# A change to a kernel

A Trainium2 kernel in Tile. Each change is traced through the code before it is run; then its result is given, and at the end why.

## The inputs

The reference program's inputs, by name, type and shape:

~~~text
L0_attn_x: float32 [8, 1024, 256]
L0_attn_Wg: float32 [384, 256]
L0_attn_Wi: float32 [384, 256]
L0_attn_conv_w: float32 [384, 1, 4]
L0_attn_conv_b: float32 [384]
L0_attn_lru_Wi: float32 [384, 384]
L0_attn_lru_bi: float32 [384]
L0_attn_lru_Wg: float32 [384, 384]
L0_attn_lru_bg: float32 [384]
L0_attn_lam: float32 [384]
L0_attn_Wo: float32 [256, 384]
L0_ffn_W_r: float32 [256, 256]
L0_ffn_W_k: float32 [256, 256]
L0_ffn_W_v: float32 [256, 256]
L0_ffn_mu_r: float32 [256]
L0_ffn_mu_k: float32 [256]
~~~

## The kernel

This version passes the check below. Parts that the changes do not touch are left out, as marked.

~~~python
from contextlib import ExitStack
import concourse.bass as bass
import concourse.tile as tile
from concourse import mybir
from concourse._compat import with_exitstack
from concourse.masks import make_identity
F32 = mybir.dt.float32
AF = mybir.ActivationFunctionType
ALU = mybir.AluOpType
P = 128
NT = 512
BLOCK = 32
X0 = BLOCK
K = 4
LN_EPS = 1e-5
BETA_EPS = 1e-6
HC = 3
DC = 2
COL_CONV_W = 0
COL_CONV_B = COL_CONV_W + K * HC
COL_BI = COL_CONV_B + HC
COL_BG = COL_BI + HC
COL_LAM = COL_BG + HC
COL_MU_R = COL_LAM + HC
COL_MU_K = COL_MU_R + DC
# ... lines 26 to 221 stand in the diff
def kernel_body(
    ctx: ExitStack,
    tc: tile.TileContext,
    x: bass.AP,
    params: bass.AP,
    w_g: bass.AP,
    w_i: bass.AP,
    lru_wi: bass.AP,
    lru_wg: bass.AP,
    w_o: bass.AP,
    w_r: bass.AP,
    w_k: bass.AP,
    w_v: bass.AP,
    out: bass.AP,
):
    nc = tc.nc
    B, S, D = x.shape
    TT = S // P
    HALVES = [slice(h * NT, (h + 1) * NT) for h in range(2)]
    assert S == 2 * NT
    const = ctx.enter_context(tc.tile_pool(name="const", bufs=1))
    psum = ctx.enter_context(tc.tile_pool(name="psum", bufs=1, space=bass.MemoryType.PSUM))
    def fixed(name, shape, dtype=F32):
        return const.tile([P] + shape, dtype, tag=name, name=name)
    par = fixed("par", [COLS])
    half_b = fixed("half_b", [2 * HC])
    mu_rest = fixed("mu_rest", [2 * DC])
    ident = fixed("ident", [P])
    ln_eps = fixed("ln_eps", [1])
    beta_eps = fixed("beta_eps", [1])
    xt = fixed("xt", [TT, D])
    sides = [fixed(f"side{n}", [TT, D]) for n in range(2)]
    mvs = [fixed(f"mv{n}", [TT, nc.vector.BN_AGGR_DIM]) for n in range(3)]
    st = fixed("st", [TT, nc.vector.BN_STATS_DIM])
    stds = [fixed(f"std{n}", [TT]) for n in range(2)]
    xnT = fixed("xnT", [DC, X0 + S])
    mixes = {"k": fixed("xk", [DC, S]), "r": fixed("xr", [DC, S])}
# ... lines 259 to 262 left out
    xsum = fixed("xsum", [4, NT])
    ysum = fixed("ysum", [4, NT])
    r_parts = [fixed(f"rsum{n}", [NT]) for n in range(3)]
    def sums_for(which, s):
        if which == "r":
            own = list(r_parts)
        else:
            home = {"x": xsum, "y": ysum, "v": xsum, "k": sides[s % 2], "o": tr}[which]
            home = home if which in "xyv" else home.rearrange("p a b -> p (a b)")
            own = [home[:, i, :] if which in "xyv" else home[:, i * NT : (i + 1) * NT] for i in range(4)]
        if which in "kr":
            own = [own[0], mixes[which][:, 0, HALVES[1]], own[1], own[2]]
        return own
    def halves_for(which, s):
        if which == "x":
            return lambda c, h: xnT[:, c, X0 + h * NT : X0 + (h + 1) * NT]
# ... lines 279 to 282 left out
    def key_home(s):
        home = ysum.rearrange("p a b -> p (a b)") if s < B - 1 else xt.rearrange("p t d -> p (t d)")
        return home.rearrange("p (c s) -> p c s", s=S)
    fives = [fixed(f"five{n}", [NT]) for n in range(3)]
    banks = [psum.tile([P, NT], F32, tag=f"bank{n}", name=f"bank{n}") for n in range(8)]
    warm = fives[0].bitcast(mybir.dt.bfloat16)[:, 0:NT]
    free = list(range(8))
    five_next = [0]
    def take():
        return free.pop(0)
    def give(b):
        free.append(b)
    def column(c):
        return par[:, c : c + 1]
    def load_weight(engine, name, src):
        family, first = ROWS[name]
        engine.dma_start(families[family][:, :, first * P : first * P + src.shape[2]], src)
# ... lines 300 to 317 left out
    ROWS = {"i": ("u", 0), "g": ("u", HC), "lg": ("l", 0), "li": ("l", HC), **{n: (n, 0) for n in "krvo"}}
    families = {
        "u": fixed("w_u", [DC, 2 * HC * P]),
        "l": fixed("w_l", [HC, 2 * HC * P]),
        **{n: fixed(f"w_{n}", [DC, D]) for n in "krv"},
        "o": fixed("w_o", [HC, D]),
    }
    sums = {n: fixed(f"sum_{n}", [4, HC if n in "ul" else 1, P]) for n in families}
    def block(family, row, c):
        return families[family][:, c, row * P : (row + 1) * P]
    def rows_of(pair, apart):
        return (pair, pair + HC) if apart else (2 * pair, 2 * pair + 1)
    def halve(name):
        nc.gpsimd.tensor_scalar(families[name], families[name], 0.5, None, ALU.mult)
    def weight_sums(family, apart=False):
        order = "p c (r n m) -> p c r n m" if apart else "p c (n r m) -> p c r n m"
        pairs = families[family].rearrange(order, r=2, m=P)
        s = sums[family]
# ... lines 336 to 340 left out
    def product(b, weight, tokens, start=False):
        nc.tensor.matmul(banks[b], weight, tokens, start=start, stop=True, skip_group_check=True)
    def product_by_token(b, weight, tokens, start=False):
        for j in range(4):
            p = slice(j * P, (j + 1) * P)
            nc.tensor.matmul(
                banks[b][:, p],
# ... lines 348 to 351 left out
                skip_group_check=True,
# ... lines 353 to 359 left out
    era = ["early"]
    def at(t, f, *args, of=""):
        shown = args[1:] if f.__code__.co_varnames[:1] == ("s",) else args
        shown = ["LR"[a.start // NT] if isinstance(a, slice) else str(a) for a in shown]
        name = " ".join([of or era[0], f.__name__, *shown]).strip()
        if name in places:
            t = base[0] + places[name]
        steps.append((t, len(steps), f, args, name))
    def pe(f, *args, length=1):
        steps.append((clock[0], len(steps), f, args, ""))
        clock[0] += length
    def now():
        return clock[0]
    class Group:
        def __init__(self, name, family, pair, rows, chunk, tsum, out, third=None, by_token=False, finish=True):
# ... lines 375 to 378 left out
            self.name, self.family, self.pair, self.chunk, self.tsum = name, family, pair, chunk, tsum
            self.out, self.third = out, third
            self.bank = {}
        def at(self, t, f, *args):
            at(t, f, *args, of=self.name)
        def step(self, n):
            T, chunk, third = self.tsum, self.chunk, self.third
            S = [sums[self.family][:, i, self.pair, :] for i in range(4)]
            def A(r, c):
                return block(self.family, self.rows[r], c)
            bank = self.bank
            extra = 1 if third else 0
            def into(key, lhsT, rhs, new=False):
                if new:
                    bank[key] = take()
                self.product(bank[key], lhsT, rhs, start=new)
            def seed():
                bank["B"] = take()
                nc.scalar.copy(banks[bank["B"]], banks[bank["A"]])
            def five():
                self.five = fives[five_next[0] % 3]
                five_next[0] += 1
                nc.scalar.copy(self.five, banks[bank["C"]])
            def fork_c():
                nc.vector.tensor_tensor(banks[bank["C"]], banks[bank["B"]], self.five, ALU.add)
            def fork_d():
                if third:
                    bank["D"] = take()
                    self.d = self.view(banks[bank["D"]])
                else:
                    self.d = self.out(1, 1, None, self.view(self.five))
                nc.vector.tensor_tensor(
                    self.d, self.view(banks[bank["B"]]), self.view(self.five), ALU.add
                )
            def late():
                self.out(1, 1, self.d, self.d)
            def evict(key, r, h):
                self.out(r, h, self.view(banks[bank[key]]))
                give(bank[key])
            t = now()
            if n == 1:
                pe(into, "A", A(0, 0), chunk(0, 0), True)
                pe(into, "C", S[0], T[0], True)
                self.at(t + 1.1, seed)
                self.at(t + 2.1, five)
            elif n == 2:
                pe(into, "A", A(0, 1), chunk(1, 0))
# ... lines 426 to 429 left out
                self.at(now() + 0.1, fork_c)
            elif n == 3:
                pe(into, "B", S[2], T[1])
                pe(into, "C", S[3], chunk(1, 1))
                if third:
                    pe(into, "C", A(0, 2), third(1))
                self.at(t + 1.1, fork_d)
                self.at(now() + 0.1, evict, "C", 0, 1)
                if self.finish:
                    self.at(t + 2.0, late)
            elif n == 4:
                pe(into, "B", A(1, 1), T[3])
                if third:
                    pe(into, "B", A(1, 2), third(0))
                self.at(now() + 0.1, evict, "B", 1, 0)
            else:
                pe(into, "D", A(1, 2), third(1))
                self.at(now() + 0.1, evict, "D", 1, 1)
    def plain(name, family, pair, chunk, chunks, out):
        def one(r, h):
            b = held[r, h] = take()
            for c in range(chunks):
                product(b, block(family, 2 * pair + r, c), chunk(c, h), start=(c == 0))
        def evict(r, h):
            b = held.pop((r, h))
            out(r, h, banks[b])
            give(b)
        held = {}
        for h in range(2):
# ... lines 459 to 464 stand in the diff
            m = (2 * gi + r) % HC
            if 2 * gi + r < HC:
                dst = u[:, m, K - 1 + h * NT : K - 1 + (h + 1) * NT]
                if src is not None and spare is None:
                    nc.scalar.copy(dst, src)
            else:
                dst = g[:, m, HALVES[h]]
                if src is not None:
                    nc.scalar.activation(dst, src, AF.Gelu)
            return dst
        return place
    def l_out(row, h, src):
        m = row % HC
        dst, b = (tr, HC) if row < HC else (ti, 0)
        nc.scalar.activation(
            dst[:, m, HALVES[h]], src, AF.Tanh, bias=half_b[:, b + m : b + m + 1], scale=0.5
        )
# ... lines 482 to 493 left out
    def l_group(s, gi):
        rows = rows_of(gi, s == B - 1)
        return Group(
            f"{'own ' if s == B - 1 else ''}l{gi}",
# ... lines 498 to 505 left out
    def k_group(s):
        ka = key_home(s)
        done = [0, 0]
        def place(r, h, src, spare=None):
            dst = ka[:, r, HALVES[h]]
            if src is not None:
                nc.scalar.activation(dst, src, AF.Relu)
# ... lines 513 to 515 left out
            return dst
        return Group("k", "k", 0, (0, 1), halves_for("k", s), sums_for("k", s), place)
    def quadrant(s, r, h):
        return sides[s % 2][:, 4 * h : 4 * h + 4, r * P : (r + 1) * P]
    def r_group(s):
        def place(r, h, src, spare=None):
            dst = quadrant(s, r, h)
            if src is not None:
                nc.scalar.activation(dst, src, AF.Tanh, scale=0.5)
            return dst
# ... lines 526 to 545 left out
    def load(s, t, n):
        nc.sync.dma_start(
            xt[:, t : t + n, :],
            x[s, t * P : (t + n) * P, :].rearrange("(t p) d -> p t d", p=P),
        )
    def load_for_squares(s):
        n = P // BLOCK
        for i in range(n):
            rows = x[s, i * S // n : (i + 1) * S // n, :].rearrange("(t c) d -> c t d", c=BLOCK)
            nc.sync.dma_start(xt[i * BLOCK : (i + 1) * BLOCK], rows)
    def stats(s, t, n):
        for a in range(t, t + n):
            nc.vector.bn_stats(st[:, a, :], xt[:, a, :])
        for a in range(t, t + n):
            nc.vector.bn_aggr(mvs[s % 3][:, a, :], st[:, a, :])
    def deviation(s, t=0, n=TT):
        nc.scalar.activation(
            stds[s % 2][:, t : t + n], mvs[s % 3][:, t : t + n, 1], AF.Sqrt, bias=ln_eps
        )
    def inverse(s, t, n):
        r, m = stds[s % 2][:, t : t + n], mvs[s % 3][:, t : t + n, 0]
        nc.vector.reciprocal(r, r)
        nc.vector.scalar_tensor_tensor(m, m, -1.0, r, ALU.mult, ALU.mult)
    def normalize(s, t, n, engine=None):
        for a in range(t, t + n):
            xa = xt[:, a, :]
            r, m = stds[s % 2][:, a : a + 1], mvs[s % 3][:, a, 0:1]
            if engine is nc.vector:
                nc.vector.tensor_scalar(xa, xa, r, m, ALU.mult, ALU.add)
            else:
                nc.scalar.activation(xa, xa, AF.Identity, bias=m, scale=r)
    def transposes(s, c, h):
        b = take()
        for t in range(4):
            nc.tensor.matmul(
                banks[b][:, t * P : (t + 1) * P],
                xt[:, 4 * h + t, c * P : (c + 1) * P],
                ident,
                is_transpose=True,
                start=(t == 0),
                stop=True,
                skip_group_check=True,
            )
        tbank[s, c, h] = b
    tbank = {}
    def put_transposed(s, c, h, engine=None):
        b = tbank.pop((s, c, h))
        dst = xnT[:, c, X0 + h * NT : X0 + (h + 1) * NT]
        if engine is nc.vector:
            nc.vector.tensor_copy(dst, banks[b])
        else:
            nc.scalar.copy(dst, banks[b])
        give(b)
    def squares(s, t):
        src = xt[:, t : t + 4, :].rearrange("p t (k e) -> p t k e", e=BLOCK)
        dst = turned_home()[:, :, t : t + 4, :].rearrange("p k t e -> p t k e")
# ... lines 602 to 605 left out
    def spread(s, i, j):
        n = P // BLOCK
        src = turned_home()[i * BLOCK : (i + 1) * BLOCK].rearrange("c (k j) t e -> c k j (t e)", k=DC)[:, :, j]
        dst = xnT[j * BLOCK : (j + 1) * BLOCK, :, X0 + i * S // n : X0 + (i + 1) * S // n]
        nc.sync.dma_start(dst, src)
    def token_sum(s, which, i):
        dst, half = sums_for(which, s), halves_for(which, s)
# ... lines 613 to 619 left out
    def token_sums(t, s, which):
        for i in range(4):
            at(t + i / 10, token_sum, s, which, i)
    MU = {"k": COL_MU_K, "r": COL_MU_R}
    def mix_before(which, c):
# ... lines 625 to 628 left out
    def mix(which, c):
        dst = mixes[which][:, c, :]
# ... lines 631 to 633 left out
    def by_token(w, lhs, t, chunks, b=None):
        if b is None:
            b = take()
        for j in range(2):
            for c in chunks:
                nc.tensor.matmul(
# ... lines 640 to 644 left out
                    skip_group_check=True,
# ... lines 646 to 652 left out
    def value(s, t):
        b = token_bank.pop(("v", t))
        o = sides[s % 2][:, t : t + 2, :]
        nc.vector.scalar_tensor_tensor(o, o, 1.0, two_tiles(b), ALU.add, ALU.mult)
        give(b)
    def add_x(s):
        rows = x[s].rearrange("(t p) d -> p t d", p=P)
# ... lines 660 to 662 left out
    def add_hawk(s, t, pieces=1):
        b = token_bank.pop(("o", s, t))
# ... lines 665 to 670 left out
        give(b)
    def out_rows(s, t, n):
        return out[s, t * P : (t + n) * P, :].rearrange("(t p) d -> p t d", p=P)
    def conv_first(m):
# ... lines 675 to 681 left out
    def conv_rest(m, k):
# ... lines 683 to 690 left out
    def decay(m):
        r = rate[:, m : m + 1]
        nc.scalar.activation(tr[:, m, :], tr[:, m, :], AF.Exp, bias=r, scale=r)
    def decay_square(m):
        nc.scalar.activation(q[:, m, :], tr[:, m, :], AF.Square)
    def decay_rest(m):
        nc.vector.tensor_scalar(q[:, m, :], q[:, m, :], -1.0, 1.0, ALU.mult, ALU.add)
    def beta(m):
        nc.scalar.activation(q[:, m, :], q[:, m, :], AF.Sqrt, bias=beta_eps)
    def gated_input(m, p=slice(0, S)):
        nc.vector.scalar_tensor_tensor(ti[:, m, p], ti[:, m, p], 1.0, y[:, m, p], ALU.add, ALU.mult)
    def scaled_input(m, p=slice(0, S)):
        nc.vector.scalar_tensor_tensor(ti[:, m, p], ti[:, m, p], 0.5, q[:, m, p], ALU.mult, ALU.mult)
    def recur(m, p=slice(0, S)):
        before = 0.0 if p.start == 0 else q[:, m, p.start - 1 : p.start]
        nc.vector.tensor_tensor_scan(q[:, m, p], tr[:, m, p], ti[:, m, p], before, ALU.mult, ALU.add)
    def gated_state(s, m, p=slice(0, S)):
        g = gs[s % 2]
        nc.vector.tensor_tensor(g[:, m, p], g[:, m, p], q[:, m, p], ALU.mult)
    def tp(s):
        for h in range(2):
            for c in range(DC):
                pe(transposes, s, c, h, length=0.5)
                at(now() + 0.1, put_transposed, s, c, h)
    def turned(t, s):
        for n in range(2):
            at(t + 2 * n, squares, s, 4 * n)
        for i in range(P // BLOCK):
            for j in range(P // BLOCK):
                at(t + 4 + i / 10 + j / 100, spread, s, i, j)
        if s + 1 < B:
            load_next(t + 5, s + 1)
    def load_next(t, s):
        at(t, load_for_squares, s)
        for a in range(TT):
            at(t + 12 + a, stats, s, a, 1)
    def values(s, t):
        pe(v_product, s, t, length=2)
        at(now() + 0.1, value, s, t)
        if t == TT - 2:
            at(now() + 1, add_x, s)
    def outs(s, t, pieces=1, add=0):
        if (s, t) == (B - 1, 0):
            pe(o_product, s, t, range(2), length=2)
            pe(o_product, s, t, range(2, HC))
        else:
            pe(o_product, s, t, length=3)
        at(max(add, now() + 0.1), add_hawk, s, t, pieces)
    def mixing(act, dve, which):
        for c in range(DC):
            at(act + 1.3 * c, mix_before, which, c)
            at(dve + 1.6 * c, mix, which, c)
    def chain(s, b, last):
        if s + 2 < B:
            at(b + 7.2, deviation, s + 2)
            at(b + 10, inverse, s + 2, 0, TT)
        for m in range(HC):
            at(b + [7.3, 8.5, 10.5][m], beta, m)
            at(b + [0.5, 1.7, 7.5][m], gated_input, m)
            at(b + [9, 13.2, 19][m], scaled_input, m)
            for h in range(2):
                at(b + [10.3, 15.2, 20.5][m] + 1.5 * h, recur, m, HALVES[h])
            at(b + (43 + m / 2 if last else 32.6 + m / 2), gated_state, s, m)
    def convolution(act, dve):
        for m in range(HC):
            at(act[m], conv_first, m)
            for k in range(1, K):
                at(dve[m] + 1.5 * (k - 1), conv_rest, m, k)
    def decays(b):
        for m in range(HC):
            at(b + [2.2, 2.3, 5.3][m], decay, m)
            at(b + [4, 6, 7][m], decay_square, m)
            at(b + [9.5, 10.5, 11.5][m], decay_rest, m)
    with tc.manual_schedule():
# ... lines 765 to 767 left out
        make_identity(nc, ident)
        for t in range(0, TT, 2):
            load(0, t, 2)
            if t == 2:
                load_weight(nc.scalar, "i", w_i)
                nc.scalar.dma_start(par, params)
                nc.scalar.preload_act_table(AF.Sqrt)
        load_weight(nc.sync, "g", w_g)
        load_weight(nc.sync, "k", w_k)
        load_weight(nc.sync, "r", w_r)
        load_weight(nc.sync, "lg", lru_wg)
        load_weight(nc.sync, "li", lru_wi)
        load_weight(nc.sync, "v", w_v)
        load_weight(nc.sync, "o", w_o)
        nc.gpsimd.memset(xnT[:, :, X0 - 1 : X0], 0.0)
        nc.gpsimd.memset(u[:, :, 0 : K - 1], 0.0)
        def busy(n):
            for _ in range(n):
# ... lines 786 to 823 stand in the diff
        at(30.0, weight_sums, "l")
        at(40, weight_sums, "v")
        at(41, weight_sums, "o")
        for n, f in enumerate(decay_rate()):
            def constant(n, f=f):
                f()
            at(45.7 + n / 100, constant, n)
        clock[0] = 0.0
        lgs = {}
        era[0] = ""
        for s in range(B):
            b = base[0] = now()
            first, last = s == 0, s == B - 1
            places.clear()
            places.update(PLACES["last" if last else ["first", "second", "middle"][min(s, 2)]])
            us = [u_group(s, n) for n in range(3)]
# ... lines 840 to 846 stand in the diff
                us[2].step(2)
                ks.step(1)
                us[1].step(3)
                us[2].step(3)
                ks.step(2)
                rs.step(1)
                us[1].step(4)
                us[2].step(4)
                ks.step(3)
                rs.step(2)
                ks.step(4)
                rs.step(3)
                rs.step(4)
            else:
                before = lgs[s - 1]
                os = o_group(s - 1)
                us[0].step(1)
                before.step(4)
                us[0].step(2)
                before.step(5)
                chain(s - 1, b, last)
                token_sums(b + 12, s, "r")
                us[1].step(1)
                ks.step(1)
                us[0].step(3)
                us[1].step(2)
                ks.step(2)
                us[0].step(4)
                us[2].step(1)
                us[1].step(3)
                ks.step(3)
                us[2].step(2)
                us[1].step(4)
                ks.step(4)
                rs.step(1)
                us[2].step(3)
                rs.step(2)
# ... lines 884 to 900 stand in the diff
                for t in range(0, TT, 2):
                    values(s, t)
                token_sums(now() - 0.1, s, "y")
                ls[0].step(1)
                ls[0].step(2)
                ls[1].step(1)
            elif not last:
                token_sums(b + 36.5, s, "v")
                vs.step(1)
                rs.step(4)
                vs.step(2)
                token_sums(b + 41.5, s - 1, "o")
                os.step(1)
                vs.step(3)
                os.step(2)
                vs.step(4)
                at(now() + 1, add_x, s)
                token_sums(now() + 1.1, s, "y")
# ... lines 919 to 924 left out
            if not last:
                if first:
                    ls[0].step(3)
                    tp(1)
                    load_next(now() + 1, 2)
                late = 1.5
                token_sums(now() + late, s + 1, "x")
                mixing(now() + late + 0.5, now() + late + 3.5, "k")
                token_sums(now() + late + 6.7, s + 1, "k")
                mixing(now() + late + 3.1, now() + late + 6.7, "r")
                if not first:
# ... lines 936 to 939 left out
                decays(now())
# ... lines 941 to 947 left out
            else:
                token_sums(b + 36.5, s, "v")
# ... lines 950 to 952 left out
                at(b + 8, weight_sums, "l", True)
                token_sums(now(), s, "y")
# ... lines 955 to 958 left out
                at(now() + 1, add_x, s)
# ... lines 960 to 964 left out
                d = now()
# ... lines 966 to 974 left out
                e = now()
# ... lines 976 to 978 left out
                era[0] = "own"
                for t in range(0, TT, 2):
                    outs(s, t, 2)
                L, R = HALVES
                at(d - 4, decay, 0)
                at(d - 3, decay_square, 0)
                at(d - 2, decay_rest, 0)
                at(d + 8, decay, 1)
                at(d + 8.1, decay_square, 1)
                at(d + 8.5, decay_rest, 1)
                at(d + 10.2, beta, 0)
                at(d + 10.3, beta, 1)
                at(d + 17.2, decay, 2)
                at(d + 17.3, decay_square, 2)
                at(e - 1.5, decay_rest, 2)
                at(e + 0.2, beta, 2)
                at(d + 1.2, gated_input, 0)
                at(d + 11.3, scaled_input, 0)
                at(d + 15.16, recur, 0, L)
                at(d + 15.17, recur, 0, R)
                at(e + 0.4, gated_state, s, 0, L)
                at(e + 0.5, gated_state, s, 1, L)
                at(e + 2.0, gated_state, s, 0, R)
                at(e + 2.1, gated_state, s, 1, R)
                at(d + 9, gated_input, 1)
                at(d + 15.4, scaled_input, 1)
                at(d + 15.5, recur, 1)
                at(e - 0.5, gated_input, 2, L)
                at(e + 1.7, gated_input, 2, R)
                for p, t in ((L, 1.4), (R, 4.4)):
                    at(e + t, scaled_input, 2, p)
                    at(e + t + 0.1, recur, 2, p)
                    at(e + t + 0.2, gated_state, s, 2, p)
# ... lines 1012 to 1014 left out
def kernel(**inputs):
# ... lines 1016 to 1021 left out
    def transposed(w):
        w = w.T
        return _np.ascontiguousarray(w.reshape(-1, P, w.shape[1]).transpose(1, 0, 2))
    def columns(v):
        return v.reshape(-1, P).T
# ... lines 1027 to 1060 left out
~~~

## The check

Each version is built for the chip and then run in the instruction-level simulator with its race detector on. The run must end, and the outputs must be finite and agree with the reference within bounds. A version can fail by a data race, a semaphore race, a deadlock, NaN or inf, wrong values, a read of memory that it has not written, or a refusal by the build. The simulator fills memory that was never written with NaN and refuses most reads of bytes that still belong to an earlier tile. Tile gives a tile its slot at its first write; tiles of one tag take their slots in the order in which the code first writes them, while other ready work may be reordered; a deadlock over slots is found when the kernel is built.

## Change 1, to the kernel above

~~~diff
--- before.py
+++ after.py
@@ -26,196 +26,12 @@
 COLS = COL_MU_K + DC
 PLACES = {
     "first": {
-        "early weight_sums u": 0.0, "u0_0 evict 0 0": 2.36, "u0_0 evict 1 0": 3.49,
-        "early weight_sums k": 3.93, "early parameters": 3.98, "early weight_sums r": 3.99,
-        "early load 0 8": 4.0, "early mix_before k 0": 4.0, "early token_sum x 0": 4.88,
-        "early token_sum x 2": 5.16, "early mix_before k 1": 5.2, "early mix k 0": 6.32,
-        "u0_0 evict 0 1": 6.43, "early mix_before r 0": 7.11, "early token_sum x 1": 7.82,
-        "u0_0 evict 1 1": 8.36, "early mix k 1": 8.98, "u1 seed": 9.36, "conv_first 1": 10.05,
-        "early token_sum k 0": 10.48, "second stats 0 1": 10.52, "u2 seed": 11.39,
-        "second stats 1 1": 11.39, "early token_sum x 3": 11.65, "u1 five": 12.07,
-        "second stats 2 1": 12.26, "u2 five": 12.75, "early token_sum k 1": 12.81,
-        "second stats 3 1": 13.13, "u1 evict A 0 0": 13.44, "early token_sum k 2": 13.97,
-        "early mix_before r 1": 14.12, "u1 fork_c": 14.36, "early token_sum k 3": 15.13,
-        "second stats 4 1": 15.17, "conv_first 0": 15.35, "early halve v": 16.29, "u2 fork_c": 16.36,
-        "k seed": 17.36, "early mix r 0": 18.02, "u1 fork_d": 19.52, "u2 evict A 0 0": 19.54,
-        "early token_sum r 0": 19.68, "second stats 5 1": 20.32, "u1 evict C 0 1": 20.36,
-        "early weight_sums l": 20.85, "k five": 21.05, "u2 fork_d": 21.36, "conv_first 2": 21.73,
-        "second stats 6 1": 22.17, "u2 evict C 0 1": 23.07, "k evict A 0 0": 23.75,
-        "early constant 0": 24.44, "early mix r 1": 24.45, "u1 late": 24.7, "r seed": 25.37,
-        "k fork_c": 25.93, "early constant 1": 26.05, "early token_sum r 1": 26.09, "r five": 26.36,
-        "second stats 7 1": 26.73, "u2 late": 27.05, "early token_sum r 2": 27.26,
-        "u1 evict B 1 0": 27.73, "u2 evict B 1 0": 28.41, "early constant 2": 28.42,
-        "early token_sum r 3": 28.61, "early constant 3": 28.75, "k fork_d": 29.36,
-        "early weight_sums v": 29.77, "deviation": 30.59, "k late": 30.96, "inverse 0 8": 31.27,
-        "early weight_sums o": 31.64, "r fork_c": 32.27, "conv_rest 0 1": 32.88, "k evict B 1 0": 33.03,
-        "r fork_d": 34.36, "k evict C 0 1": 34.78, "conv_rest 0 2": 34.93, "conv_rest 1 1": 36.33,
-        "r evict A 0 0": 37.77, "conv_rest 0 3": 37.82, "r evict C 0 1": 38.44, "r evict B 1 0": 39.13,
-        "conv_rest 2 1": 39.31, "r late": 39.8, "normalize 0 1": 40.48, "token_sum y 0": 40.8,
-        "normalize 1 1": 41.18, "normalize 2 1": 41.88, "conv_rest 1 2": 41.95, "normalize 3 1": 42.58,
-        "normalize 4 1": 43.28, "conv_rest 2 2": 43.45, "normalize 5 1": 43.98, "normalize 6 1": 44.68,
-        "conv_rest 1 3": 44.93, "l0 seed": 45.24, "l0 five": 45.85, "conv_rest 2 3": 45.9,
-        "normalize 7 1": 46.3, "value 0": 46.89, "token_sum y 1": 46.89, "value 6": 47.56,
-        "token_sum y 2": 47.88, "l0 evict A 0 0": 48.22, "value 4": 48.3, "token_sum y 3": 49.02,
-        "l0 fork_c": 49.36, "value 2": 50.17, "early constant 4": 50.97, "add_x": 51.13,
-        "l1 seed": 51.13, "early constant 16": 51.15, "early constant 5": 51.34,
-        "early constant 6": 51.66, "l1 five": 51.82, "early constant 7": 51.99, "l0 fork_d": 52.36,
-        "early constant 8": 53.17, "early constant 9": 53.49, "early constant 10": 53.81,
-        "early constant 11": 54.14, "l0 evict C 0 1": 54.36, "early constant 12": 54.46,
-        "early constant 13": 54.78, "early constant 14": 54.94, "put_transposed 0 0": 54.96,
-        "early constant 15": 55.11, "early constant 17": 55.4, "put_transposed 1 0": 55.44,
-        "early constant 18": 55.58, "put_transposed 0 1": 56.01, "load_for_squares": 56.36,
-        "put_transposed 1 1": 56.69, "token_sum x 0": 56.86, "mix_before k 0": 57.38,
-        "token_sum x 2": 58.02, "l0 evict B 1 0": 58.6, "mix k 0": 59.18, "mix_before k 1": 59.4,
-        "l1 evict A 0 0": 60.63, "token_sum x 1": 60.68, "l1 fork_c": 61.36, "mix_before r 0": 61.43,
-        "token_sum k 0": 61.84, "mix k 1": 63.0, "l2 seed": 63.36, "l2 five": 64.36,
-        "token_sum x 3": 64.5, "l0 evict D 1 1": 65.05, "l1 fork_d": 65.36, "token_sum k 1": 65.67,
-        "mix_before r 1": 65.84, "stats 0 1": 66.17, "token_sum k 2": 66.83, "stats 1 1": 67.03,
-        "decay 0": 67.07, "stats 2 1": 67.9, "token_sum k 3": 67.99, "l1 evict C 0 1": 68.41,
-        "stats 3 1": 68.77, "decay_square 0": 69.21, "l2 evict A 0 0": 70.32, "l2 fork_c": 70.36,
-        "decay 1": 71.12, "mix r 0": 71.17, "l1 evict B 1 0": 72.47, "mix r 1": 72.66, "decay 2": 73.27,
-        "decay_rest 0": 74.16, "l1 evict D 1 1": 74.61, "l2 fork_d": 74.97, "decay_square 1": 75.41,
-        "stats 4 1": 75.77, "l2 evict C 0 1": 76.52, "stats 5 1": 76.64, "decay_square 2": 77.32,
-        "stats 6 1": 78.86, "stats 7 1": 79.73, "decay_rest 1": 81.18, "decay_rest 2": 85.65
     },
     "second": {
-        "token_sum r 0": -1.03, "token_sum r 1": 0.27, "gated_input 0": 1.43, "u0 seed": 2.43,
-        "token_sum r 2": 2.86, "u0 five": 3.11, "token_sum r 3": 4.02, "beta 0": 5.29,
-        "gated_input 1": 5.99, "u0 fork_c": 7.42, "l2 evict B 1 0": 8.02, "scaled_input 0": 8.22,
-        "u0 evict A 0 0": 8.82, "u1 seed": 9.5, "l2 evict D 1 1": 10.18, "recur 0 L": 10.45,
-        "u1 five": 10.98, "k seed": 11.67, "gated_input 2": 11.91, "k five": 12.35, "u0 fork_d": 13.33,
-        "recur 0 R": 14.14, "beta 1": 14.53, "u1 fork_c": 15.59, "u0 evict C 0 1": 15.76,
-        "scaled_input 1": 16.4, "u1 evict A 0 0": 16.44, "k evict A 0 0": 17.12, "beta 2": 17.81,
-        "k fork_c": 17.82, "gated_state 0": 18.62, "u0 evict B 1 0": 19.03, "u2 seed": 19.72,
-        "scaled_input 2": 20.05, "u2 five": 20.4, "deviation": 21.08, "conv_first 0": 21.46,
-        "u1 fork_d": 21.48, "token_sum o 0": 21.48, "recur 1 L": 22.64, "u1 evict C 0 1": 22.81,
-        "conv_first 1": 23.49, "k fork_d": 24.09, "conv_first 2": 24.83, "recur 2 L": 24.9,
-        "k late": 26.18, "u2 fork_c": 26.36, "k evict C 0 1": 27.0, "inverse 0 8": 27.17,
-        "recur 1 R": 27.54, "normalize 0 1": 28.79, "recur 2 R": 28.98, "r seed": 29.49,
-        "k evict B 1 0": 30.16, "gated_state 1": 30.43, "u2 fork_d": 31.86, "token_sum v 2": 31.86,
-        "r five": 31.96, "normalize 1 1": 32.64, "gated_state 2": 33.01, "normalize 2 1": 33.34,
-        "r fork_c": 34.31, "token_sum v 0": 34.31, "u2 evict A 0 0": 35.13, "conv_rest 0 1": 35.2,
-        "u1 evict B 1 0": 35.81, "u2 evict C 0 1": 36.49, "r fork_d": 36.69, "token_sum v 1": 36.69,
-        "r evict A 0 0": 37.17, "conv_rest 0 2": 37.84, "v seed": 38.36, "normalize 3 1": 39.04,
-        "token_sum o 1": 39.32, "v five": 39.74, "squares 0": 39.9, "normalize 4 1": 40.42,
-        "token_sum v 3": 40.48, "normalize 5 1": 41.11, "v evict A 0 0": 41.36, "token_sum o 2": 41.63,
-        "normalize 6 1": 41.81, "v fork_c": 42.36, "normalize 7 1": 42.51, "token_sum o 3": 42.78,
-        "u2 evict B 1 0": 43.2, "squares 4": 43.37, "o seed": 44.02, "o five": 44.7,
-        "conv_rest 0 3": 44.78, "spread 0 0": 44.94, "spread 0 1": 45.01, "spread 0 2": 45.08,
-        "spread 0 3": 45.15, "spread 1 0": 45.22, "spread 1 1": 45.29, "spread 1 2": 45.36,
-        "r evict B 1 0": 45.38, "spread 1 3": 45.43, "spread 2 0": 45.5, "r evict C 0 1": 46.05,
-        "v fork_d": 46.27, "token_sum y 0": 46.43, "r late": 46.74, "v evict C 0 1": 47.06,
-        "u1 late": 47.41, "conv_rest 1 1": 47.86, "u2 late": 48.09, "o fork_c": 49.36,
-        "conv_rest 2 1": 49.93, "spread 2 1": 49.94, "spread 2 2": 50.08, "spread 2 3": 50.32,
-        "spread 3 0": 50.55, "spread 3 1": 50.78, "spread 3 2": 51.0, "spread 3 3": 51.23,
-        "conv_rest 1 2": 51.33, "load_for_squares": 51.47, "o fork_d": 52.81, "conv_rest 2 2": 53.61,
-        "l0 seed": 54.36, "conv_rest 1 3": 55.11, "l0 five": 55.36, "mix_before k 0": 56.5,
-        "conv_rest 2 3": 56.6, "mix_before k 1": 57.58, "o evict A 0 0": 57.87, "token_sum y 1": 57.87,
-        "v evict B 1 0": 58.56, "mix_before r 0": 58.61, "token_sum y 2": 58.88,
-        "l0 evict A 0 0": 59.78, "token_sum y 3": 60.02, "l0 fork_c": 60.36, "mix_before r 1": 60.58,
-        "o evict C 0 1": 61.16, "token_sum x 0": 61.18, "token_sum x 2": 62.34, "l1 seed": 62.36,
-        "v late": 63.5, "token_sum x 1": 64.3, "l0 fork_d": 64.36, "l1 five": 64.47, "stats 0 1": 65.17,
-        "add_x": 65.47, "mix k 0": 65.89, "l0 evict C 0 1": 66.36, "decay 0": 67.3, "stats 1 1": 67.39,
-        "token_sum x 3": 67.39, "stats 2 1": 68.26, "token_sum k 0": 68.55, "l0 evict B 1 0": 68.64,
-        "stats 3 1": 69.13, "decay_square 0": 69.44, "mix k 1": 69.86, "l1 evict A 0 0": 70.55,
-        "l1 fork_c": 71.36, "token_sum k 1": 71.52, "stats 4 1": 72.17, "l0 evict D 1 1": 72.36,
-        "token_sum k 2": 72.68, "stats 5 1": 73.03, "l2 seed": 73.36, "mix r 0": 73.85,
-        "decay 1": 74.05, "token_sum k 3": 75.34, "l1 fork_d": 75.36, "l2 five": 75.39,
-        "decay_square 1": 76.07, "stats 6 1": 76.17, "mix r 1": 76.89, "l1 evict C 0 1": 77.36,
-        "decay 2": 78.3, "decay_rest 0": 78.39, "decay_rest 1": 79.2, "l2 evict A 0 0": 79.64,
-        "l2 fork_c": 80.36, "decay_square 2": 80.44, "stats 7 1": 81.17, "decay_rest 2": 81.89,
-        "l1 evict B 1 0": 82.36, "l1 evict D 1 1": 83.36, "l2 fork_d": 84.36, "l2 evict C 0 1": 94.36
     },
     "middle": {
-        "token_sum r 0": -1.17, "gated_input 0": -0.0, "beta 0": 0.33, "token_sum r 1": 1.42,
-        "u0 seed": 1.56, "beta 1": 2.24, "scaled_input 0": 2.58, "u0 five": 3.47, "token_sum r 2": 4.01,
-        "beta 2": 4.15, "recur 0 L": 5.17, "u0 evict A 0 0": 5.38, "u0 fork_c": 6.63,
-        "token_sum r 3": 6.63, "l2 evict B 1 0": 7.56, "recur 0 R": 7.79, "l2 evict D 1 1": 9.16,
-        "gated_input 1": 9.32, "u1 seed": 9.96, "k seed": 10.64, "gated_input 2": 10.75,
-        "u1 five": 11.32, "k five": 12.01, "scaled_input 1": 12.17, "u0 fork_d": 13.6,
-        "deviation": 14.19, "gated_state 0": 14.4, "u0 evict C 0 1": 14.57, "u1 evict A 0 0": 15.25,
-        "u1 fork_c": 15.83, "conv_first 0": 15.93, "token_sum o 0": 15.99, "scaled_input 2": 17.15,
-        "k evict A 0 0": 17.28, "u0 evict B 1 0": 18.36, "k fork_c": 18.58, "conv_first 1": 19.19,
-        "recur 1 L": 19.38, "u2 seed": 20.53, "recur 2 L": 20.84, "u2 five": 21.21, "u1 fork_d": 22.29,
-        "u1 evict C 0 1": 22.36, "inverse 0 8": 23.1, "conv_first 2": 23.19, "k fork_d": 23.47,
-        "recur 1 R": 24.27, "k late": 24.53, "normalize 0 1": 25.21, "recur 2 R": 25.73,
-        "k evict C 0 1": 25.91, "u2 fork_c": 27.18, "normalize 1 1": 27.71, "gated_state 1": 27.98,
-        "k evict B 1 0": 28.41, "gated_state 2": 29.4, "r seed": 30.19, "token_sum v 0": 30.82,
-        "r five": 30.87, "u2 fork_d": 31.36, "normalize 2 1": 31.55, "token_sum v 2": 31.98,
-        "normalize 3 1": 32.26, "normalize 4 1": 32.95, "squares 0": 33.12, "token_sum v 1": 33.14,
-        "token_sum o 1": 34.19, "r fork_c": 34.36, "u2 evict A 0 0": 34.76, "conv_rest 0 1": 34.97,
-        "u1 evict B 1 0": 35.33, "u2 evict C 0 1": 36.0, "r fork_d": 36.44, "token_sum v 3": 36.44,
-        "r evict A 0 0": 36.69, "normalize 5 1": 37.36, "conv_rest 0 2": 37.59, "v seed": 38.36,
-        "normalize 6 1": 39.04, "token_sum o 2": 39.08, "v five": 39.74, "conv_rest 0 3": 40.23,
-        "normalize 7 1": 40.42, "u2 evict B 1 0": 41.11, "token_sum o 3": 41.72, "r evict B 1 0": 41.79,
-        "v fork_c": 42.36, "r evict C 0 1": 42.47, "token_sum y 0": 42.87, "r late": 43.14,
-        "squares 4": 43.16, "o seed": 43.82, "o five": 44.5, "conv_rest 1 1": 44.57,
-        "spread 0 0": 44.74, "spread 0 1": 44.81, "spread 0 2": 44.87, "spread 0 3": 44.94,
-        "spread 1 0": 45.01, "spread 1 1": 45.08, "spread 1 2": 45.15, "u1 late": 45.18,
-        "spread 1 3": 45.22, "spread 2 0": 45.29, "u2 late": 45.86, "v fork_d": 46.06,
-        "conv_rest 2 1": 46.86, "v evict A 0 0": 48.34, "o fork_c": 49.36, "spread 2 1": 49.85,
-        "conv_rest 1 2": 49.93, "spread 2 2": 49.95, "spread 2 3": 50.1, "spread 3 0": 50.34,
-        "spread 3 1": 50.57, "spread 3 2": 50.8, "spread 3 3": 51.02, "load_for_squares": 51.26,
-        "v evict C 0 1": 51.33, "o fork_d": 52.12, "conv_rest 2 2": 52.92, "l0 seed": 54.36,
-        "conv_rest 1 3": 54.42, "l0 five": 55.36, "conv_rest 2 3": 55.91, "mix_before k 0": 56.29,
-        "o evict A 0 0": 57.4, "token_sum y 1": 57.4, "mix_before k 1": 57.51, "v evict B 1 0": 58.2,
-        "token_sum y 2": 58.56, "mix_before r 0": 58.74, "token_sum y 3": 59.72,
-        "l0 evict A 0 0": 59.96, "l0 fork_c": 60.36, "mix_before r 1": 60.76, "token_sum x 0": 60.88,
-        "o evict C 0 1": 61.16, "token_sum x 2": 62.04, "l1 seed": 62.36, "v late": 63.2,
-        "token_sum x 1": 64.0, "l1 five": 64.17, "l0 fork_d": 64.36, "add_x": 65.16, "mix k 0": 65.17,
-        "l0 evict C 0 1": 66.36, "mix k 1": 66.66, "decay 0": 67.3, "stats 0 1": 68.16,
-        "token_sum k 0": 68.16, "l0 evict B 1 0": 68.64, "stats 1 1": 69.03, "token_sum x 3": 69.32,
-        "decay_square 0": 69.44, "stats 2 1": 69.9, "token_sum k 1": 70.49, "l1 evict A 0 0": 70.55,
-        "stats 3 1": 70.77, "l1 fork_c": 71.5, "token_sum k 2": 71.65, "stats 4 1": 72.3,
-        "l0 evict D 1 1": 72.36, "token_sum k 3": 72.81, "stats 5 1": 73.17, "l2 seed": 73.36,
-        "mix r 0": 73.97, "decay 1": 74.05, "l2 five": 75.39, "l1 fork_d": 75.47,
-        "decay_square 1": 76.07, "mix r 1": 76.27, "l1 evict C 0 1": 77.36, "decay_rest 0": 77.77,
-        "decay 2": 78.3, "decay_rest 1": 78.58, "stats 6 1": 79.39, "l2 evict A 0 0": 79.64,
-        "l2 fork_c": 80.36, "decay_square 2": 80.44, "stats 7 1": 81.17, "decay_rest 2": 81.89,
-        "l1 evict B 1 0": 82.36, "l1 evict D 1 1": 83.36, "l2 fork_d": 84.36, "l2 evict C 0 1": 94.36
     },
     "last": {
-        "token_sum r 0": -1.17, "gated_input 0": -0.0, "beta 0": 0.33, "token_sum r 1": 1.42,
-        "u0 seed": 1.56, "beta 1": 2.24, "scaled_input 0": 2.58, "u0 five": 3.47, "token_sum r 2": 4.01,
-        "beta 2": 4.15, "recur 0 L": 5.17, "u0 evict A 0 0": 5.38, "u0 fork_c": 6.63,
-        "token_sum r 3": 6.63, "l2 evict B 1 0": 7.56, "recur 0 R": 7.79, "l2 evict D 1 1": 9.16,
-        "weight_sums l True": 9.24, "u1 seed": 9.96, "k seed": 10.64, "u1 five": 11.32, "k five": 12.01,
-        "u0 fork_d": 12.36, "gated_input 1": 13.17, "u0 evict C 0 1": 13.36, "conv_first 0": 14.19,
-        "gated_input 2": 14.59, "u1 evict A 0 0": 15.53, "u1 fork_c": 16.02, "k evict A 0 0": 16.36,
-        "scaled_input 1": 16.82, "k fork_c": 18.25, "u0 evict B 1 0": 18.36, "scaled_input 2": 19.05,
-        "conv_first 1": 19.19, "conv_rest 0 1": 20.48, "u2 seed": 20.53, "u2 five": 21.21,
-        "u1 fork_d": 21.97, "u1 evict C 0 1": 22.36, "conv_rest 0 2": 22.78, "u1 late": 23.05,
-        "conv_first 2": 23.73, "k fork_d": 24.28, "conv_rest 0 3": 25.08, "k late": 25.24,
-        "u2 evict A 0 0": 25.93, "u2 fork_c": 26.58, "k evict C 0 1": 26.61, "token_sum y 0": 26.74,
-        "conv_rest 1 1": 27.9, "k evict B 1 0": 28.4, "conv_rest 2 1": 29.39, "r seed": 30.18,
-        "r five": 30.86, "token_sum v 0": 30.88, "u2 fork_d": 31.36, "u1 evict B 1 0": 31.55,
-        "token_sum v 2": 32.05, "u2 late": 32.33, "u2 evict C 0 1": 33.0, "conv_rest 1 2": 33.2,
-        "r evict A 0 0": 33.69, "r fork_c": 34.42, "token_sum v 1": 34.42, "u2 evict B 1 0": 34.82,
-        "conv_rest 2 2": 35.2, "r fork_d": 36.69, "token_sum v 3": 36.69, "r evict C 0 1": 37.36,
-        "conv_rest 1 3": 37.84, "v seed": 38.36, "r late": 39.04, "conv_rest 2 3": 39.32,
-        "v five": 39.72, "r evict B 1 0": 40.4, "token_sum y 1": 40.81, "v evict A 0 0": 41.36,
-        "token_sum y 2": 41.96, "v fork_c": 42.36, "token_sum y 3": 43.12, "own l0 seed": 43.36,
-        "recur 1 L": 44.28, "own l0 five": 44.36, "v fork_d": 45.73, "v evict C 0 1": 46.52,
-        "recur 2 L": 47.33, "own l0 evict A 0 0": 48.36, "v late": 48.78, "own l0 fork_c": 49.59,
-        "v evict B 1 0": 50.38, "recur 1 R": 51.18, "add_x": 51.35, "own l1 seed": 51.36,
-        "own l1 five": 52.36, "own l0 fork_d": 53.36, "gated_state 0": 54.17,
-        "own l0 evict C 0 1": 55.36, "recur 2 R": 55.59, "own decay 0": 56.3, "gated_state 1": 57.05,
-        "own l0 evict B 1 0": 57.64, "own decay_square 0": 58.44, "gated_state 2": 58.47,
-        "own l1 evict A 0 0": 59.55, "own decay_rest 0": 59.9, "own l1 fork_c": 60.7,
-        "own beta 0": 62.37, "own l2 seed": 63.59, "own l2 five": 64.28, "own l1 fork_d": 64.36,
-        "own l0 evict D 1 1": 66.46, "own l1 evict C 0 1": 67.26, "own gated_input 0": 67.42,
-        "own decay 1": 68.2, "own scaled_input 0": 68.98, "own l1 evict B 1 0": 69.54,
-        "own decay_square 1": 70.34, "own recur 0 L": 70.55, "own l2 evict A 0 0": 71.45,
-        "own l1 evict D 1 1": 72.25, "own l2 fork_c": 72.36, "own decay_rest 1": 73.17,
-        "own gated_input 1": 73.97, "own gated_state 0 L": 75.38, "own beta 1": 75.61,
-        "own l2 fork_d": 76.36, "own scaled_input 1": 77.17, "own recur 1": 79.39,
-        "own l2 evict C 0 1": 79.86, "own l2 evict B 1 0": 80.66, "own decay 2": 81.46,
-        "own gated_input 2 L": 82.09, "own gated_state 1 L": 82.9, "own decay_square 2": 82.94,
-        "own gated_state 1 R": 83.69, "own l2 evict D 1 1": 84.03, "own decay_rest 2": 84.49,
-        "own gated_input 2 R": 85.29, "own recur 0 R": 86.1, "own beta 2": 86.94,
-        "own scaled_input 2 L": 88.34, "own recur 2 L": 89.28, "own gated_state 2 L": 90.86,
-        "own scaled_input 2 R": 91.66, "own gated_state 0 R": 92.45, "own recur 2 R": 93.25,
-        "own gated_state 2 R": 94.85
     },
 }
 @with_exitstack
@@ -459,6 +275,31 @@
             for r in range(2):
                 pe(one, r, h, length=chunks)
                 at(now() + 0.1, evict, r, h, of=name)
+    def plain_quarters(name, family, pair, out):
+        def quarter(r, f):
+            h, n = divmod(f, 2)
+            if n == 0:
+                held[r, h] = take()
+            p = slice(n * NT // 2, (n + 1) * NT // 2)
+            for c in range(DC):
+                nc.tensor.matmul(
+                    banks[held[r, h]][:, p],
+                    block(family, 2 * pair + r, c),
+                    xnT[:, c, X0 + f * NT // 2 : X0 + (f + 1) * NT // 2],
+                    start=(n == 0 and c == 0),
+                    stop=True,
+                    skip_group_check=True,
+                )
+        def evict(r, h):
+            b = held.pop((r, h))
+            out(r, h, banks[b])
+            give(b)
+        def step(f, r):
+            pe(quarter, r, f)
+            if f % 2:
+                at(now() + 0.1, evict, r, f // 2, of=name)
+        held = {}
+        return step
     def u_out(s):
         g = gs[s % 2]
         def place(gi, r, h, src, spare=None):
@@ -786,38 +627,68 @@
                 b = take()
                 nc.tensor.matmul(banks[b], warm[:, 0:P], warm, start=True, stop=True)
                 give(b)
-        def prepare(h):
-            stats(0, 4 * h, 2)
-            stats(0, 4 * h + 2, 2)
-            deviation(0, 4 * h, 4)
-            inverse(0, 4 * h, 4)
-            for t in range(4):
-                normalize(0, 4 * h + t, 1, nc.vector if t % 2 == 0 else None)
-        def turn(h):
-            for c in range(DC):
-                transposes(0, c, h)
-            for c in range(DC):
-                put_transposed(0, c, h, nc.vector if c else None)
+        def early_stats(f):
+            stats(0, 2 * f, 2)
+        def early_deviation(f):
+            deviation(0, 2 * f, 2)
+        def early_inverse(f):
+            inverse(0, 2 * f, 2)
+        def early_normalize(f, t):
+            normalize(0, 2 * f + t, 1, nc.vector if t else None)
+        def early_transposes(f):
+            b = tbank["early", f] = take()
+            for n in range(4):
+                c, t = divmod(n, 2)
+                nc.tensor.matmul(
+                    banks[b][:, n * P : (n + 1) * P],
+                    xt[:, 2 * f + t, c * P : (c + 1) * P],
+                    ident,
+                    is_transpose=True,
+                    start=(n == 0),
+                    stop=True,
+                    skip_group_check=True,
+                )
+        def early_put(f):
+            b = tbank.pop(("early", f))
+            dst = xnT[:, :, X0 + 2 * f * P : X0 + 2 * (f + 1) * P]
+            nc.scalar.copy(dst, banks[b].rearrange("p (c s) -> p c s", c=DC))
+            give(b)
+        def early_ready(t, f):
+            at(t, early_stats, f)
+            at(t + 0.1, early_deviation, f)
+            at(t + 0.2, early_inverse, f)
+            for n in range(2):
+                at(t + 0.3 + n / 10, early_normalize, f, n)
+        def early_turn(f):
+            pe(early_transposes, f, length=0.5)
+            at(now() + 0.1, early_put, f)
         def parameters():
             nc.vector.tensor_scalar(half_b, par[:, COL_BI : COL_BG + HC], 0.5, None, ALU.mult)
             nc.vector.tensor_scalar(
                 mu_rest, par[:, COL_MU_R : COL_MU_K + DC], -1.0, 1.0, ALU.mult, ALU.add
             )
-        busy(26)
-        prepare(0)
-        turn(0)
-        busy(4)
+        busy(15)
+        for f in range(2):
+            early_stats(f)
+            early_deviation(f)
+            early_inverse(f)
+            for n in range(2):
+                early_normalize(f, n)
+            if f == 0:
+                early_transposes(0)
+                early_put(0)
+                busy(2)
         places.update(PLACES["first"])
         at(0.02, parameters)
         at(1.0, weight_sums, "u")
-        at(0.05, prepare, 1)
-        at(3.99, turn, 1)
-        at(4.5, load, 1, 0, TT)
-        token_sums(4.05, 0, "x")
-        mixing(4.2, 5.5, "k")
-        token_sums(9, 0, "k")
-        mixing(10, 12, "r")
-        token_sums(16, 0, "r")
+        early_ready(0.1, 2)
+        early_ready(1.8, 3)
+        at(6.8, load, 1, 0, TT)
+        token_sums(6.7, 0, "x")
+        mixing(6.8, 8.1, "k")
+        token_sums(11.6, 0, "k")
+        mixing(12.6, 14.6, "r")
+        token_sums(17.5, 0, "r")
         at(8, halve, "v")
         at(1.5, weight_sums, "k")
         at(13, weight_sums, "r")
@@ -840,7 +711,12 @@
             ls = [l_group(s, n) for n in range(3)]
             ks, rs, vs = k_group(s), r_group(s), v_group(s)
             if first:
-                plain("u0_0", "u", 0, us[0].chunk, DC, us[0].out)
+                quarters = plain_quarters("u0_0", "u", 0, us[0].out)
+                for f in range(4):
+                    quarters(f, 0)
+                    if f < 3:
+                        early_turn(f + 1)
+                    quarters(f, 1)
                 us[1].step(1)
                 us[2].step(1)
                 us[1].step(2)
@@ -884,17 +760,17 @@
                 us[2].step(4)
                 rs.step(3)
             if first:
-                convolution((8.2, 9.5, 20.3), (14.2, 20.2, 25.2))
+                convolution((9.7, 11, 21.8), (15.7, 21.7, 26.7))
                 for t in range(TT):
-                    at(b + 31 + t / 100, stats, 1, t, 1, of="second")
-                at(b + 33, deviation, 1)
-                at(b + 34, inverse, 1, 0, TT)
+                    at(b + 32 + t / 100, stats, 1, t, 1, of="second")
+                at(b + 34, deviation, 1)
+                at(b + 35, inverse, 1, 0, TT)
             else:
                 start = b + 28
                 convolution((b + 22, b + 25, b + 28), (start, start + 4.5, start + 9))
             if not last:
                 for t in range(TT):
-                    at(b + (36 if first else 20) + t, normalize, s + 1, t, 1)
+                    at(b + (37 if first else 20) + t, normalize, s + 1, t, 1)
                 if not first:
                     turned(b + 28, s + 1)
             if first:
~~~

### Trace

1. Hunks in order.
 - `PLACES`: all four tables emptied, so every `at(...)` keeps its own time `t`.
 - `plain_quarters` added: takes banks, writes halves `[:, p]`, reads `xnT` by 256 tokens.
 - `prepare`/`turn` replaced by `early_stats` to `early_turn`: `xt`, `mvs[0]`, `stds[0]`, `xnT`, one bank per quarter.
 - Prologue: `busy(15)`, quarters 0 and 1 inline, quarters 2 and 3 scheduled; `load(1)` moves 4.5 to 6.8, and sums and mixes of sequence 0 move later.
 - First body: 8 quarter steps and 3 turns replace `plain`.
 - `convolution` times gain 1.5; stats, deviation, inverse and normalize of sequence 1 gain 1.

2. Names and arguments. `at(t, f, *args, of="")` looks up `if name in places`; with empty tables the branch never runs. `at(t, early_stats, f)` passes an integer. `evict`'s first variable is `r`, not `s`. The steps carry `len(steps)` as tie break, so functions are not compared. No name is undefined: `tbank` is defined before use and the key `("early", f)` is both stored and popped.

3. Early transposes, f=0. `c, t = divmod(n, 2)`: n=0,1 give c=0, tiles 0 and 1; n=2,3 give c=1. Column block n*128 equals c*256 + t*128, so `"p (c s) -> p c s"` with c=2 yields [128,2,256]. The destination `xnT[:, :, X0 + 2*f*P : X0 + 2*(f+1)*P]` is also [128,2,256]. For f=3 it is X0+768 to X0+1024, inside X0+S. The bank holds 512 fp32, one 2 KiB bank. ScalarE may read PSUM, and its output is SBUF.

4. Accumulation in `quarter`. Does the second half lose or inherit data? r=0, h=0: f=0, c=0 has `start=True`, clears the bank's bits and writes columns 0-255; c=1 adds. f=1 has n=1, start False: columns 256-511 have clear bits, so c=0 overwrites, and c=1 adds. The Trainium skill's PSUM page states exactly this: the first matmul's clear covers the whole 2 KiB bank, and a later matmul without it overwrites where clear. The intervening transposes and the other row take other banks. For f=2,3 a fresh bank is taken with start again. The values are correct.

5. Order on the first body, by hand. quarter(0,0) at 0; transposes 1 at 1, put 1.6; quarter(1,0) at 1.5. quarter(0,1) at 2.5, after put 1.6; evict 3.6; transposes 2 at 3.5, put 4.1; quarter(1,1) at 4, evict 5.1. quarter(0,2) at 5, after put 4.1; transposes 3 at 6, put 6.6; quarter(1,2) at 6.5, reading quarter 2 only. quarter(0,3) at 7.5, evict 8.6; quarter(1,3) at 8.5, evict 9.6. Clock ends at 9.5. Each `xnT` quarter is written before its first read.

6. Are the inputs of the transposes normalized? Quarters 0 and 1 are normalized inline. Quarter 2: stats 0.1, deviation 0.2, inverse 0.3, normalize 0.4 and 0.5, transposes 3.5. Quarter 3: 1.8 through 2.2, transposes 6. `load(1)` at 6.8 overwrites `xt` after transposes 3 at 6; the dependency is then a tracked write-after-read. Closed.

7. Sums and mixes. `token_sums(6.7, 0, "x")` starts after put 3 at 6.6 and ends 7.0; `us[1].step(1)` is at 9.5; `weight_sums u` at 1.0. Mixes k: before 6.8 and 8.1, mix 8.1 and 9.7; sums k from 11.6. Two-chunk groups take seven products; with step 2 as two, `ks.step(1)` is at 17.5. Mixes r: 12.6, 13.9, then 14.6, 16.2; sums r 17.5 to 17.8; `rs.step(1)` at 25.5. `parameters` at 0.02 precedes the mixes. All hold.

8. Convolution. Rows 0 and 1 are complete at 8.6 and 9.6; `conv_first` 0 and 1 are at 9.7 and 11. Row 2 comes from us[1]: step 3 spans 19.5 to 21.5, evict C at 21.6, `conv_first 2` at 21.8. Narrow, but ordered. The last `conv_rest` is near 29.7, before sums y at 45.4.

9. Free banks. Can `free.pop(0)` meet an empty list? In the quarters, two held banks plus one for transposes. At 17.5: u1 B,C, u2 B,C, k A make 5, and k's C at 18.5 and its seed at 18.6 make 7. At rs.step(1) with its seed: u1 B, u2 B, k B,C, r A,B,C make 7. No exhaustion; immediate evictions hold banks for less time than the removed tables did.

10. Do the bare times invert anything the tables had kept right? Sequence 1: stats 32 to 32.07, deviation 34, inverse 35, normalize 37 to 44, `tp(1)` from about 55.5. Sums y at 45.4 overwrite `ysum`, which was the key home; the last `v_product` is issued at 43.5, before it. `value 0` at 39.6 follows r's last evict at 37.6. Next, `load_next(now() + 1, 2)` follows the transposes of sequence 1.

11. Second body. gated_input 1 at b+1.7 needs l2's C evict, at b+0.1 when step 3 ends the first body. gated_input 2 at b+7.5 needs l2's D: u0.1, before.4, u0.2, before.5 end at b+7, evict b+7.1. Spreads start at b+32; u2.step(3) issues its last `chunk(1,1)` product at b+31, and u2.step(4) reads a sum and no `xnT`. Sums v start at b+36.5, after u2.step(4) at b+34. These margins are slim, yet correct. `turned_home` and parts of the loop are left out, so the storage behind `squares` is not checkable.

12. Decays and last body. The `ls` steps near `decays(now())` are left out. In the last body: decay d-4, square d-3, rest d-2, beta d+10.2, scaled d+11.3, recur d+15.16 and d+15.17, gated state from e+0.4. recur 1 at d+15.5 follows scaled_input 1 at d+15.4. The half-2 chain runs scaled, recur, gated at 0.1 spacing. Producer precedes consumer in each.

13. Removed `busy` matmuls only warmed the array and gave their bank back; no result hangs on them. SBUF tiles are unchanged, so space does not grow.

14. Weighing: no certain fault appears. The riskiest new access is the second-half matmul at `start=(n == 0 and c == 0)`, closed by the cleared bank bits. The remaining risk is an ordering in left-out lines exposed by empty `PLACES`. The forecast is a pass.

Verdict before the run: it passes the check (chance of passing: 82 in 100).

### Result

The version passed the check.

## Why change 1 passed

A near version read memory that it had not written, or went out of bounds:

~~~text
RuntimeError: Attempt to read data for sbuf tensor xnT_76 (id: 21) accessed memory that's uninitialized
~~~

From that version to this one:

~~~diff
--- before.py
+++ after.py
@@ -684,10 +684,10 @@
         early_ready(0.1, 2)
         early_ready(1.8, 3)
-        at(4.5, load, 1, 0, TT)
-        token_sums(4.05, 0, "x")
-        mixing(4.2, 5.5, "k")
-        token_sums(9, 0, "k")
-        mixing(10, 12, "r")
-        token_sums(16, 0, "r")
+        at(6.8, load, 1, 0, TT)
+        token_sums(6.7, 0, "x")
+        mixing(6.8, 8.1, "k")
+        token_sums(11.6, 0, "k")
+        mixing(12.6, 14.6, "r")
+        token_sums(17.5, 0, "r")
         at(8, halve, "v")
         at(1.5, weight_sums, "k")
@@ -761,9 +761,9 @@
                 rs.step(3)
             if first:
-                convolution((8.2, 9.5, 20.3), (14.2, 20.2, 25.2))
+                convolution((9.7, 11, 21.8), (15.7, 21.7, 26.7))
                 for t in range(TT):
-                    at(b + 31 + t / 100, stats, 1, t, 1, of="second")
-                at(b + 33, deviation, 1)
-                at(b + 34, inverse, 1, 0, TT)
+                    at(b + 32 + t / 100, stats, 1, t, 1, of="second")
+                at(b + 34, deviation, 1)
+                at(b + 35, inverse, 1, 0, TT)
             else:
                 start = b + 28
@@ -771,5 +771,5 @@
             if not last:
                 for t in range(TT):
-                    at(b + (36 if first else 20) + t, normalize, s + 1, t, 1)
+                    at(b + (37 if first else 20) + t, normalize, s + 1, t, 1)
                 if not first:
                     turned(b + 28, s + 1)
~~~

The place that could break most easily is the first read of `xnT` by `token_sum` and `mix_before`. The last quarter of `xnT` now arrives late: `early_turn(3)` issues its transposes at 6 and `early_put` at 6.6. `token_sums(6.7, 0, "x")` and `mixing(6.8, 8.1, "k")` come after it, and `at(6.8, load, 1, 0, TT)` comes after the transposes that read `xt`.

In the near version these stood at 4.05, 4.2 and 4.5, while quarter 2 is put at 4.1 and quarter 3 at 6.6. The message names `xnT_76` as uninitialized, which fits. It names no reader; a `token_sum x` is likely, as part of its body is left out.

Two more faults of the near version are masked (not run). The load at 4.5 would replace normalized `xt` before quarter 3's transposes. The `conv_first` times 8.2, 9.5 and 20.3 precede the evictions at 8.6, 9.6 and 21.6; 9.7, 11 and 21.8 follow them.

The deciding rule is read from the step tuples, which begin with `t`, with the sort itself left out: a traced read sees only writes placed before it, so each consumer's `t` must exceed its producer's, or equal it with the consumer's step added later. The message fits it.

The half-bank start is sound too: by the Trainium skill's PSUM page the first start clears the whole bank's bits, so columns 256-511 are overwritten first.

On a chip. No chip run of this version is shown, and a pass in the simulator leaves that open.

The trace in hindsight. The forecast was right. Steps 5 to 8 decided it: puts at 1.6, 4.1, 6.6, then sums at 6.7, load at 6.8 and convolutions at 9.7, 11 and 21.8. Step 9 is false where it says "immediate evictions hold banks for less time than the removed tables did": `u0_0` row 0, half 0 is now held from 0 to 3.6, against 2.36 in the removed table. Its "No exhaustion" was counted only for the quarters and at two later moments of the first body; the pass settles the rest for the simulator. Steps 7 to 10 rest on left-out lines of `Group.step(2)`, and steps 11 and 12 on left-out loop lines. Step 14 names the PSUM start as riskiest; the near version broke at the `xnT` reads instead.

To carry over. When a producer in a manually timed schedule is split into later pieces, recompute the time of its last write and compare every hard-coded reader, and every overwrite of its source, with that time.
